# A change to a kernel

A Trainium2 kernel in raw Bass. Each change is traced through the code before it is run; then its result is given, and at the end why.

## The inputs

From the reference program:

~~~python
kernel_name = 'mk_sandwich_d1_jaxref_r8_b0f2b5'
~~~

The reference program's inputs, by name, type and shape:

~~~text
L0_attn_x: float32 [8, 256, 256]
L0_attn_Wq: float32 [256, 256]
L0_attn_Wk: float32 [256, 64]
L0_attn_Wv: float32 [256, 64]
L0_attn_Wo: float32 [256, 256]
L0_attn_b_out: float32 [256]
L0_ffn_w_router: float32 [8, 256]
L0_ffn_wg: float32 [8, 640, 256]
L0_ffn_wu: float32 [8, 640, 256]
L0_ffn_wd: float32 [8, 256, 640]
L0_ffn_sg: float32 [2, 640, 256]
L0_ffn_su: float32 [2, 640, 256]
L0_ffn_sd: float32 [2, 256, 640]
~~~

## The kernel

This version passes the check below. Parts that the changes do not touch are left out, as marked.

~~~python
from contextlib import ExitStack
import concourse.bass as bass
from concourse import mybir
F32 = mybir.dt.float32
F32R = mybir.dt.float32r
BF16 = mybir.dt.bfloat16
U32 = mybir.dt.uint32
ALU = mybir.AluOpType
ACT = mybir.ActivationFunctionType
AXX = mybir.AxisListType.X
P = 128
NB = 8
NT = 16
NG = 8
NE = 8
IC = 5
TG = 4
BLK = 256
NK = (2 * NT * P + NE * (BLK - 1)) // BLK
SUB = 2 * NK
DENSE = TG * IC
LAST = DENSE + IC * NK
NC = LAST + DENSE
PIECES = ((0, 2), (2, 4), (4, 5))
EPS = 1e-5
LEAD = 7
START = -18
LAG = 16
EARLY = 55
JOIN = 64
LAST4 = NT - 4
SCALE = 8 ** -0.5
FRONT = {"f_stats": -95, "f_dev": -93, "f_norm": -88, "f_turn": -85, "f_turned": -85, "f_qkv": -78, "f_taken": -79, "f_rope":
         -74, "f_first": -69, "f_second": -68, "f_third": -66, "q1": -57, "q1_out": -57, "q0": -54, "q0_out": -56, "k": -49,
         "k_out": -50}
FRONT0 = {"f_stats": -102, "f_dev": -93, "f_norm": -88, "f_turn": -85, "f_turned": -85, "f_qkv": -78, "f_taken": -79, "f_rope":
          -75, "f_first": -69, "f_second": -68, "f_third": -66, "q1": -59, "q1_out": -59, "q0": -56, "q0_out": -58, "k": -51,
          "k_out": -51}
FRONT1 = {"f_stats": -102, "f_dev": -93, "f_norm": -88, "f_turn": -85, "f_turned": -85, "f_qkv": -78, "f_taken": -79, "f_rope":
          -75, "f_first": -69, "f_second": -68, "f_third": -66, "q1": -57, "q1_out": -57, "q0": -54, "q0_out": -56, "k": -49,
          "k_out": -49}
BACK = {"b_turn": 46, "b_turned": 46, "b_out": 53, "b_taken": 53, "b_stats": 54, "b_dev": 55, "b_add": 59, "b_stats2": 61,
        "b_dev2": 61, "b_norm2": 65, "b_turn2": 70, "b_high": 70, "b_low": 71, "b_route": 75, "b_kept": 75}
ORDER = "a 2 b x s0 d l s1 s2 m0 v W V w t m1 m2 T s3 m3"
PICKS = ((0, 14), (14, 2))
TAILS = (2, 2, 2, 3, 1, 3, 1, 2, 2, 2, 2, 2, 2, 2)
RANK, TOKEN, ROWS0 = 11, 18, 19.0
PICK = {3: [(0, 0)], 4: [(0, 1)], 5: [(0, 2), (0, 3), (0, 4)], 6: [(0, 5), (0, 6)], 7: [(0, 7), (0, 8)], 8: [(0, 9), (1, 0), (1,
        1), (1, 2), (1, 3), (1, 4), (1, 5), (1, 6), (1, 7), (1, 8)], 9: [(1, 9)]}
CHOOSE = {9: [0, 1, 2], 10: [3, 4], 11: [5, 6, 7, 8], 12: [9, 10, 11, 12], 13: [13, 14, 15], 14: [16, 17], 15: [18], 16: [19],
          17: [20], 18: [21, 22]}
def sequence(c):
    return 0 if c < DENSE else 1 + (c - DENSE) // IC if c < LAST else NK + 1
def plan():
# ... lines 55 to 58 left out
    halves, turns, turned, pairs, divided = [], [], [], [], []
    def sides(n):
        for b in range(NB):
            for stages, lag in (((FRONT0, FRONT1)[b] if b < 2 else FRONT, LAG), (BACK, 16)):
                for what, at in stages.items():
                    for T in range(2):
                        if n == max(32 * b + at + lag * T, 4 * START):
                            out.append((what, 2 * b + T))
    def step(n):
        firsts = ahead.get(n, [])
        for o in ORDER.split():
            if o == "2" and 0 <= n < 64:
                out.append(("pass2", n))
            if o == "x" and 0 <= n < 64:
                out.append(("exp", n))
            if o == "a":
                out.extend(("early", k) for k in firsts)
            if o == "d":
                out.extend(("tops", k) for k in firsts)
            if o == "b":
                out.extend(("late", k) for k in firsts)
            if o == "l":
                out.extend(("lates", k) for k in firsts)
            if o == "w" and 0 <= n - 2 < 64:
                out.append(("weigh", n - 2))
            if o == "W" and 0 <= n - 2 < 64 and n % 2:
                out.append(("weighed", (n - 2) // 2))
                pairs.append((n - 2) // 2)
            if o == "v":
                out.extend(("back", k) for k in pairs)
                divided.extend(pairs)
                pairs.clear()
            if o == "V":
                out.extend(("divide", k) for k in divided)
                divided.clear()
            if o == "m0":
                for k in firsts:
                    if k % 4 == 3:
                        out.append(("neg", k // 4, 0))
                        halves.append([k // 4, 1])
            if o in ("m1", "m2", "m3"):
                for h in halves[:1]:
                    if h[1] == int(o[1]):
                        out.append(("neg", h[0], h[1]))
                        h[1] += 1
                        if h[1] == 4:
                            turns.append(halves.pop(0)[0])
            if o == "t":
                out.extend(("turn", m) for m in turns)
                turned.extend(turns)
                turns.clear()
            if o == "T":
                out.extend(("turned", m) for m in turned)
                turned.clear()
            if o[0] == "s":
                sides(4 * n + int(o[1]))
# ... lines 115 to 170 left out
def banks(stages):
    use, after, lates, pair, count, ring = {}, {}, {}, {}, [0] * 8, [3, 4, 5, 6]
    for s in stages:
        if s[0] == "ring":
            ring = list(s[1])
        elif s[0] in ("f_turn", "f_qkv", "q0", "q1", "k", "early", "late", "turn", "back", "b_turn", "b_out", "b_turn2", "b_route"):
            n = 2 if s[0] == "late" else 1
            b = min((b for b in ring if b + n - 1 in ring), key=lambda b: max(ring.index(b + m) for m in range(n)))
            wide = max(pair.get(b + m, 0) for m in range(n))
# ... lines 180 to 198 left out
        elif s[0] in ("xt", "rank", "token"):
# ... lines 200 to 207 left out
class Waits:
    def __init__(self, eng):
        self.eng, self.known = eng, {}
    def wait_ge(self, sem, value):
        if value > self.known.get(sem, 0):
            self.eng.wait_ge(sem, value)
            self.known[sem] = value
def build(nc, x, wqkv, wo, bout, wr, wsh, wa, wb, wc, rope, cf32, cbf, crf, out):
    ctx = ExitStack()
    with ctx:
        def sem(name):
            return ctx.enter_context(nc.semaphore(name))
        def sb(name, shape, dt, stack=ctx):
            return stack.enter_context(nc.sbuf_tensor(name, shape, dt))
        PS = ctx.enter_context(nc.psum_tensor("PS", [P, 4096], F32))
        def bank(b, lo=0, hi=512):
            return PS[:, 512 * b + lo:512 * b + hi]
        X1 = sb("X1", [P, NT, 256], F32)
        XH = sb("XH", [P, 2, NT * P], F32R)
        XL = sb("XL", [P, 2, NT * P], F32R)
        RAW = sb("RAW", [P, 3840], F32)
        BN = sb("BN", [P, 51, 6], F32)
        MV = sb("MV", [P, 51, 2], F32)
        VE = sb("VE", [P, 48], F32)
        RS = sb("RS", [P, 48], F32)
        mhalf = sb("mhalf", [P, 1], F32)
        CF = sb("CF", [P, 512], F32)
        identf = CF[:, 0:128]
        LT = CF[:, 128:192]
# ... lines 237 to 241 left out
        CR = sb("CR", [P, 256], BF16)
        EW = sb("EW", [P, NT, 2 * NE], F32)
        ES = sb("ES", [P, NT, NE], F32)
        CMB = sb("CMB", [P, NT, NE], F32)
        CTX = sb("CTX", [P, 2, 2, 256], F32)
        CTT = sb("CTT", [P, 2, 256], F32)
        YY = sb("YY", [P, 2, 256], F32)
        BO = sb("BO", [P, 256], F32)
        WO = sb("WO", [P, 2, 256], F32)
        WRF = sb("WRF", [P, 16], F32)
        WRX = sb("WRX", [P, 2, 2, 8], F32R)
        BB = sb("BB", [1, 3, 256], BF16)
        BR = sb("BR", [1, 2, 256], F32)
        B3 = sb("B3", [3, 256], BF16)
        ones3 = sb("ones3", [3, 128], BF16)
        att = ExitStack()
        def ab(name, shape, dt):
            return sb(name, shape, dt, att)
        QC = ab("QC", [P, 2, 32, 64], BF16)
        KC = ab("KC", [P, 2, NG, 2, 64], BF16)
        WQ = ab("WQ", [P, 2, 384], F32)
        ROPE = ab("ROPE", [P, 2, 16], F32)
        XN = ab("XN", [P, 2, 256], F32)
        XNT = ab("XNT", [P, 2, 256], F32)
        RQ = ab("RQ", [P, 2, 384], F32)
        RA = ab("RA", [P, 2, 320], F32)
        RB = ab("RB", [P, 2, 320], F32)
        RR = ab("RR", [P, 2, 320], F32)
        RT = ab("RT", [P, 2, 320], F32)
        QT = ab("QT", [P, 3, 16, 256], BF16)
        KT = ab("KT", [P, 3, NG, 256], BF16)
        VZ = ab("VZ", [P, 4, 2, 4, 96], F32)
        YC = ab("YC", [P, 2, 256], F32)
        RC = ab("RC", [P, 2, 8], F32)
        NMT = ab("NMT", [48, 2, 256], BF16)
        NM = ab("NM", [P, 2, 2, 16], F32)
        NR = ab("NR", [P, 2, 16], F32)
        NBF = ab("NBF", [P, 2, 48], BF16)
        PF = ab("PF", [P, 3, 1536], F32)
        CB = ab("CB", [P, 2 * 128], BF16)
# ... lines 282 to 284 left out
        WH = [sb("WH0", [P, 3840], F32R)]
        WL = [sb("WL0", [P, 3840], F32R)]
        SS = sb("SS", [P, 2, 512], F32)
        HF = sb("HF", [P, 2, 512], F32)
        HH = sb("HH", [P, 4, 512], F32R)
        HL = sb("HL", [P, 4, 512], F32R)
        ACC = sb("ACC", [P, NT, 256], F32)
        early = ExitStack()
        RK = sb("RK", [P, 3, 1024], F32, early)
        E46 = sb("E46", [P, 2 * NT, SUB], BF16, early)
        OHV = sb("OHV", [P, 2 * NT, 2, SUB], BF16, early)
        ALO = sb("ALO", [P, 2 * NT, P], BF16, early)
        early.close()
        late = ExitStack()
        YG = sb("YG", [P, NT - 1, 2, 256], F32, late)
# ... lines 300 to 302 left out
        SG = sb("SG", [P, 3, 128], F32)
        SM = sb("SM", [P, 2, 16], F32)
        SELB = sb("SELB", [P, NT, NE], BF16)
        CNT = sb("CNT", [P, 8], F32)
        C64 = sb("C64", [P, 64], F32)
        NBK = sb("NBK", [P, 8], F32)
        BASE = sb("BASE", [P, 8], F32)
        END = sb("END", [P, 8], F32)
        SL = sb("SL", [P, NT, NE], F32)
        EQ = sb("EQ", [P, NT, NE], F32)
        SAB = sb("SAB", [P, 2, NT], F32)
        SUMS = sb("SUMS", [P, NT], F32)
        WAB = sb("WAB", [P, 2, NT], F32)
        SIDX = sb("SIDX", [P, 2 * NT], U32)
        LOU = sb("LOU", [P, 2, 2 * NT], U32)
        LOF = sb("LOF", [P, 2, 2 * NT], F32)
        IDS = sb("IDS", [P, 2 * SUB], F32)
        XIDX = sb("XIDX", [P, SUB], U32)
        GE = sb("GE", [P, NK, NE], F32)
        EB = sb("EB", [P, NK], F32)
        WIDX = sb("WIDX", [P, NK], U32)
        XG = sb("XG", [P, 2, 2, 256], F32)
        XGH = sb("XGH", [P, 2, 512], F32R)
        XGL = sb("XGL", [P, 2, 512], F32R)
        YO = sb("YO", [P, 2, 2, 256], F32)
        XN2 = nc.dram_tensor("xn2", (NT * P, 256), F32, kind="Internal").ap()
        YS = nc.dram_tensor("ys", (SUB * P, 256), F32, kind="Internal").ap()
        full = [sem(f"full{b}") for b in range(8)]
        free = [sem(f"free{b}") for b in range(8)]
        d_x = [sem(f"d_x{b}") for b in range(NB)]
        d_nm = [sem(f"d_nm{a}") for a in range(2)]
        d_cf, d_wq, d_rp, d_cb, d_wo, d_bo, d_wr, d_cr, d_out = (
            sem(n) for n in ("d_cf", "d_wq", "d_rp", "d_cb", "d_wo", "d_bo", "d_wr", "d_cr", "d_out"))
# ... lines 336 to 340 left out
        dn4, l_acc = sem("dn4"), sem("l_acc")
        zero = sem("zero")
        wo_s, wo_c, d_b3 = sem("wo_s"), sem("wo_c"), sem("d_b3")
        f_st, f_mv, f_ve, f_rs, f_xn = (sem(n) for n in ("f_st", "f_mv", "f_ve", "f_rs", "f_xn"))
        b_st, b_mv, b_ve, b_rs, b_x1 = (sem(n) for n in ("b_st", "b_mv", "b_ve", "b_rs", "b_x1"))
        c_st, c_mv, c_ve, c_rs, c_x2, c_xh = (sem(n) for n in ("c_st", "c_mv", "c_ve", "c_rs", "c_x2", "c_xh"))
        o_st, o_mv, o_ve, o_rs, o_n, o_y = (sem(n) for n in ("o_st", "o_mv", "o_ve", "o_rs", "o_n", "o_y"))
# ... lines 348 to 357 left out
        use, after, lates = banks(stages)
        def wide(mask, k):
            return mask.unsqueeze(1).broadcast_to([P, k, 128])
        def parts_of(i):
            T = i % 2
            r = RQ[:, T, :]
            return (T, r, VZ[:, (i // 2) % 4, T, :, :].rearrange("p a (m x) -> p a m x", x=48), r[:, 320:384].rearrange("p (a m d) -> p a m d", m=2, d=8),
                    RR[:, i % 2, :].rearrange("p (h d) -> p h d", d=8),
                    RT[:, i % 2, :].rearrange("p (h d) -> p h d", d=8),
                    QC[:, T, :, :].rearrange("p h (s d) -> p h s d", d=8),
                    KC[:, T, :, :, :].rearrange("p h u (s d) -> p h u s d", d=8))
        def wide_of(c):
            return 256 if DENSE <= c < LAST else 512
        def mixed(e, c):
            if 0 <= c:
                b, k = use["up", c] if wide_of(c) == 256 else use["up", c, 1]
                e.wait_ge(free[b], k)
        def read(e, key):
            if key in use:
                b, k = use[key]
                e.wait_ge(free[b], k)
        def made(e, key):
            if key in use:
                b, k = use[key]
                e.wait_ge(full[b], k)
        block = ctx.enter_context(nc.Block())
        @block.tensor
        def _(eng):
            e = Waits(eng)
            def mm(o, l, r, start, stop=True):
                return eng.matmul(o, l, r, start=start, stop=stop, skip_group_check=True)
            def take(key):
                b, k = use[key]
                e.wait_ge(free[b], k - 1)
                e.wait_ge(n_m, after.get(key, 0))
                return b
            def half_turn(key, src, idn):
                c = take(key)
                for k in range(2):
                    t = eng.transpose(bank(c, 128 * k, 128 * k + 128), src[:, 128 * k:128 * k + 128], idn)
                t.then_inc(full[c], 1)
            def side(n, a, lo, hi):
                return KT[64 * a:64 * a + 64, n // 8 % 3, n % 8, lo:hi]
            def heads(n, a, lo, hi):
                g = n % 8
                return QT[64 * a:64 * a + 64, n // 8 % 3, 2 * g:2 * g + 2, lo:hi]
            def tops(k, c, a):
                for j in range(2):
                    at = 256 * j + 128 * a
                    t = mm(bank(c, at, at + 128), heads(k, a, 0, 128)[:, j, :], side(k, a, 0, 128), False)
                return t
            def turned(n):
                for T in range(2):
                    read(e, ("q0", 2 * (n // 8) + T))
                    read(e, ("q1", 2 * (n // 8) + T))
                    read(e, ("k", 2 * (n // 8) + T))
            def early(k):
                turned(k)
                c = take(("early", k))
                mm(bank(c).rearrange("p (a t) -> p a t", a=4), ident, wide(maskn, 4), True, False)
                if k < LEAD:
                    tops(k, c, 0).then_inc(top0, 1)
                    e.wait_ge(top0, k + 1)
                    tops(k, c, 1).then_inc(full[c], 1)
# ... lines 422 to 452 left out
            def weigh(n):
                b, g = n // 8, n % 8
                h, m = n // 2, n % 2
                e.wait_ge(zeroed, 2 * n + 2)
                e.wait_ge(v_1, 2 * b + 2)
                if m == 0:
                    e.wait_ge(ev, h)
                for kb in range(2):
                    for r in range(4):
                        j, a = r // 2, r % 2
                        at = 1024 + 256 * a + 128 * j if kb else 512 * a + 256 * j
                        n_q = 128 if kb else 256
                        o = PS[32 * r:32 * r + 32, 512 * 7 + 128 * kb:512 * 7 + 256]
                        t = mm(o, VZ[:, b % 4, kb, g // 2, 32 * m:32 * m + 32], PF[:, n % 3, at:at + n_q],
                               m + kb == 0, m == 1 and kb == 1)
                t.then_inc(pv, 1)
            def spread(key, ready, src):
                i = key[1]
                e.wait_ge(ready, i + 1)
                e.wait_ge(d_cb, 16)
                c = take(key)
                o = bank(c).bitcast(BF16)
                for n in range(8):
                    t = eng.transpose(o[:, 128 * n:128 * n + 128], src(n), ident)
                t.then_inc(full[c], 1)
# ... lines 478 to 528 left out
            def ranks():
                e.wait_ge(picked[0], 10)
                e.wait_ge(picked[1], 10)
                e.wait_ge(d_cr, 16)
                c = take(("rank", 0))
                mm(bank(c, 0, 128), CR[:, 0:128], SELB[:, :, :], True)
                for t in range(NT - 1):
                    mm(bank(c, 8 * t + 8, 128).rearrange("p (t e) -> p t e", e=8), CR[:, 128:256],
                       SELB[:, t, :].unsqueeze(1).broadcast_to([P, NT - 1 - t, NE]), False)
                for t in range(NT):
                    m = mm(bank(c, 128, 136), CR[:, 128:256], SELB[:, t, :], False)
                m.then_inc(full[c], 1)
            def tokens():
                e.wait_ge(rt, 20)
                c = take(("token", 0))
                for j in range(2 * NT):
                    m = mm(bank(c, 0, 2 * SUB), ALO[:, j, :], OHV[:, j, :, :].rearrange("p v s -> p (v s)"), j == 0, j == 2 * NT - 1)
                m.then_inc(full[c], 1)
            def turn_block(k):
                e.wait_ge(d_xg[k % 2], 32 * (k // 2 + 1))
                c = take(("xt", k))
                for q in range(2):
                    for h in range(2):
                        at = 256 * h + 128 * q
                        t = eng.transpose(bank(c, at, at + 128), XG[:, k % 2, q, 128 * h:128 * h + 128], identf)
                t.then_inc(full[c], 1)
            for s in stages:
                what, i = s[0], s[1]
                if what == "f_turn":
                    e.wait_ge(f_xn, i + 1)
                    e.wait_ge(d_cf, 16)
                    half_turn(s, XN[:, i % 2, :], identf)
                elif what == "f_qkv":
                    read(e, ("f_turn", i))
                    e.wait_ge(d_wq, 16)
                    c = take(s)
                    for k in range(2):
                        t = mm(bank(c, 0, 384), XNT[:, i % 2, 128 * k:128 * k + 128], WQ[:, k, :], k == 0, k == 1)
                    t.then_inc(full[c], 1)
                elif what in ("q0", "q1"):
                    m = int(what[1])
# ... lines 570 to 576 left out
                elif what == "turn":
# ... lines 578 to 580 left out
                    for T in range(2):
                        t = eng.transpose(o[0:48, 128 * T:128 * T + 128], NBF[:, T, :], ident)
                    t.then_inc(full[c], 1)
                elif what == "pass2":
                    pass2(i)
                elif what == "weigh":
                    weigh(i)
                elif what == "back":
                    e.wait_ge(ev, i + 1)
                    half_turn(s, YC[:, i % 2, :], identf)
                elif what == "b_turn":
                    for k in range(4):
                        read(e, ("back", 4 * (i // 2) + k))
                    half_turn(s, CTX[:, i // 2 % 2, i % 2, :], identf)
                elif what == "b_out":
                    read(e, ("b_turn", i))
                    e.wait_ge(wo_c, 2)
                    e.wait_ge(d_b3, 48)
                    c = take(s)
                    mm(bank(c, 0, 256), ones3[:, :], B3[:, :], True, False)
                    for k in range(2):
                        t = mm(bank(c, 0, 256), CTT[:, i % 2, 128 * k:128 * k + 128], WO[:, k, :], False, k == 1)
                    t.then_inc(full[c], 1)
                elif what == "b_turn2":
                    e.wait_ge(c_x2, i + 1)
                    half_turn(s, YY[:, i % 2, :], identf)
                elif what == "b_route":
# ... lines 608 to 610 left out
                    for k in range(2):
                        for a in (XH, XL):
                            t = mm(bank(c, 0, 16), a[:, k, 128 * i:128 * i + 128], WRX[:, k, :, :].rearrange("p a e -> p (a e)"),
                                   k == 0 and a is XH, k == 1 and a is XL)
                    t.then_inc(full[c], 1)
                elif what == "up":
                    up(i)
# ... lines 618 to 627 left out
        @block.scalar
        def _(eng):
            e = Waits(eng)
            eng.dma_start(CF[:, :], cf32).then_inc(d_cf, 16)
            eng.dma_start(WQ[:, :, :], wqkv.rearrange("(k p) n -> p k n", p=P)).then_inc(d_wq, 16)
            def copy(o, i):
                return eng.activation(o, i, ACT.Copy)
            for s in stages:
                what, i = s[0], s[1]
                made_by = {"f_turned": "f_turn", "f_taken": "f_qkv", "q0_out": "q0", "q1_out": "q1", "k_out": "k", "turned": "turn",
                           "b_turned": "b_turn", "b_taken": "b_out", "b_high": "b_turn2", "b_kept": "b_route", "xt": "xt"}.get(what)
                if made_by:
                    c, k = use[made_by, i]
                if what == "f_turned":
                    made(e, ("f_turn", i))
                    made(e, ("f_qkv", i - 2))
                    copy(XNT[:, i % 2, :], bank(c, 0, 256)).then_inc(free[c], 1)
                elif what == "f_taken":
                    made(e, ("f_qkv", i))
                    e.wait_ge(r_a, i - 1)
                    e.wait_ge(v_1, i - 1)
                    copy(RQ[:, i % 2, :], bank(c, 0, 384)).then_inc(free[c], 1)
                elif what in ("q0_out", "q1_out"):
                    b, T, m = i // 2, i % 2, int(what[1])
                    made(e, (what[0:2], i))
                    e.wait_ge(scored, 16 * (b - 2))
                    copy(QT[:, b % 3, 8 * m:8 * m + 8, 128 * T:128 * T + 128],
                         bank(c).bitcast(BF16).rearrange("p (n t) -> p n t", t=128)).then_inc(free[c], 1)
                elif what == "k_out":
                    b, T = i // 2, i % 2
                    kv = bank(c).bitcast(BF16).rearrange("p (n t) -> p n t", t=128)
                    made(e, ("k", i))
                    e.wait_ge(scored, 16 * (b - 2))
                    copy(KT[:, b % 3, :, 128 * T:128 * T + 128], kv).then_inc(free[c], 1)
                elif what == "turned":
                    made(e, ("turn", i))
                    for a in range(2):
                        e.wait_ge(d_nm[a], 16 * (i - 1))
                    copy(NMT[:, i % 2, :], bank(c, 0, 128).bitcast(BF16)[0:48, :]).then_inc(free[c], 1)
                elif what == "exp":
                    e.wait_ge(scored, 2 * i + 2)
                    e.wait_ge(pv, i - 2)
                    eng.activation(PF[:, i % 3, :], PS[:, 0:1536], ACT.Exp, scale=SCALE).then_inc(expd, 1)
                elif what == "weighed":
                    h = i
                    e.wait_ge(pv, 2 * h + 2)
                    made(e, ("back", h - 2))
                    copy(YC[:, h % 2, :], bank(7, 0, 256)).then_inc(ev, 1)
                elif what == "b_turned":
                    made(e, ("b_turn", i))
                    made(e, ("b_out", i - 2))
                    copy(CTT[:, i % 2, :], bank(c, 0, 256)).then_inc(free[c], 1)
                elif what == "b_taken":
                    made(e, ("b_out", i))
# ... lines 682 to 737 left out
        def _(eng):
            e = Waits(eng)
            def normed(o, src, i):
                return eng.tensor_scalar(o, src, MV[:, i, 0:1], RS[:, i:i + 1], ALU.subtract, ALU.mult)
            def rope_part(i):
                T, r, vb, v, R, Rt, Q, K = parts_of(i)
                qk = r[:, 0:320].rearrange("p (h x d) -> p h x d", x=2, d=4)
                C = ROPE[:, T, 0:8].unsqueeze(1).broadcast_to([P, 40, 8])
                S = ROPE[:, T, 8:16].unsqueeze(1).broadcast_to([P, 40, 8]).rearrange("p h (x d) -> p h x d", d=4)
                rb = RB[:, T, :].rearrange("p (h x d) -> p h x d", x=2, d=4)
                read(e, ("f_qkv", i))
                e.wait_ge(d_rp, 16)
                eng.tensor_tensor(RA[:, T, :].rearrange("p (h d) -> p h d", d=8), r[:, 0:320].rearrange("p (h d) -> p h d", d=8), C, ALU.mult)
                eng.tensor_tensor(rb[:, :, 0, :], qk[:, :, 1, :], S[:, :, 0, :], ALU.mult)
                eng.tensor_tensor(rb[:, :, 1, :], qk[:, :, 0, :], S[:, :, 1, :], ALU.mult).then_inc(r_a, 1)
            def first(i):
                T, r, vb, v, R, Rt, Q, K = parts_of(i)
                e.wait_ge(r_a, i + 1)
                eng.tensor_tensor(RR[:, T, :], RA[:, T, :], RB[:, T, :], ALU.add).then_inc(r_r, 1)
                e.wait_ge(r_r, i + 1)
                e.wait_ge(zero, 5)
                made(e, ("q0", i - 2))
                made(e, ("q1", i - 2))
                eng.tensor_copy(Q[:, :, 0:3, :], R[:, 0:32, :].unsqueeze(2).broadcast_to([P, 32, 3, 8])).then_inc(q_1, 1)
            def second(i):
                T, r, vb, v, R, Rt, Q, K = parts_of(i)
                made(e, ("k", i - 2))
                eng.tensor_copy(K[:, :, :, 1:6:2, :], R[:, 32:40, :].unsqueeze(2).unsqueeze(3).broadcast_to([P, 8, 2, 3, 8])).then_inc(k_1, 1)
                e.wait_ge(q_1, i + 1)
                eng.tensor_tensor(Rt[:, 0:32, :], R[:, 0:32, :], Q[:, :, 0, :], ALU.subtract).then_inc(q_2, 1)
                e.wait_ge(k_1, i + 1)
                eng.tensor_tensor(Rt[:, 32:40, :], R[:, 32:40, :], K[:, :, 0, 1, :], ALU.subtract).then_inc(k_2, 1)
            def third(i):
                T, r, vb, v, R, Rt, Q, K = parts_of(i)
                e.wait_ge(q_2, i + 1)
                eng.tensor_copy(Q[:, :, 3:5, :], Rt[:, 0:32, :].unsqueeze(2).broadcast_to([P, 32, 2, 8])).then_inc(q_3, 1)
                e.wait_ge(k_2, i + 1)
                eng.tensor_copy(K[:, :, :, 2:5:2, :], Rt[:, 32:40, :].unsqueeze(2).unsqueeze(3).broadcast_to([P, 8, 2, 2, 8])).then_inc(k_3, 1)
                e.wait_ge(q_3, i + 1)
                eng.tensor_tensor(Q[:, :, 5, :], Rt[:, 0:32, :], Q[:, :, 3, :], ALU.subtract).then_inc(q_4, 1)
                e.wait_ge(k_3, i + 1)
                eng.tensor_tensor(K[:, :, :, 0, :], Rt[:, 32:40, :].unsqueeze(2).broadcast_to([P, 8, 2, 8]), K[:, :, :, 2, :],
                                  ALU.subtract).then_inc(k_4, 1)
# ... lines 781 to 812 left out
            def divide(k):
                b, a = k // 4, k % 4
                c = use["back", k][0]
                src = bank(c, 0, 256).rearrange("p (t h x) -> p t h x", t=2, x=16)
                made(e, ("back", k))
                read(e, ("back", k - 1))
                eng.reciprocal(RC[:, :, :], src[:, :, :, 8]).then_inc(sums, 1)
                made(e, ("b_turn", 2 * b - 3))
                e.wait_ge(sums, k + 1)
                eng.tensor_tensor(CTX[:, b % 2, :, 64 * a:64 * a + 64].rearrange("p t (h d) -> p t h d", d=8), src[:, :, :, 0:8],
                                  RC[:, :, :].unsqueeze(3).broadcast_to([P, 2, 8, 8]), ALU.mult).then_inc(free[c], 1)
# ... lines 824 to 968 left out
            def up(c):
                n = wide_of(c)
                b, k = use["up", c] if n == 256 else use["up", c, 1]
                if n == 256:
                    e.wait_ge(silu, c - DENSE + 1)
                else:
                    read(e, ("up", c, 0))
                e.wait_ge(full[b], k)
                e.wait_ge(h_hi, c - 1)
                e.wait_ge(h_lo, c - 1)
                eng.tensor_tensor(HF[:, c % 2, 0:n], SS[:, c % 2, 0:n], bank(b, 512 - n, 512) if n == 256 else bank(b),
                                  ALU.mult).then_inc(free[b], 1)
            def combine(c):
                tg = (c if c < DENSE else c - LAST) // IC
                e.wait_ge(dn, c + 1)
                for q in range(4):
# ... lines 985 to 992 left out
                    if q % 2:
                        t.then_inc(free[b], 1)
            def mix(i):
                tg, q = i // 4, i % 4
                b, k = use["down", IC * tg, 4 + q // 2]
                e.wait_ge(free[b], k)
                e.wait_ge(rt, 23)
                e.wait_ge(d_yg[i], 32)
                for k in range(2):
                    e.wait_ge(ymix, 2 * i + k)
                    eng.scalar_tensor_tensor(out=ACC[:, i, :], in0=YG[:, i % (NT - 1), k, :], scalar=WAB[:, k, i:i + 1], in1=ACC[:, i, :],
                                             op0=ALU.mult, op1=ALU.add).then_inc(ymix, 1)
            for s in stages:
                what, i = s[0], s[1]
                if what == "f_stats":
                    e.wait_ge(d_x[i // 2], 16)
                    eng.bn_stats(BN[:, i, :], X1[:, i, :]).then_inc(f_st, 1)
                elif what == "f_dev":
                    e.wait_ge(f_st, i + 1)
                    eng.bn_aggr(MV[:, i, :], BN[:, i, :]).then_inc(f_mv, 1)
                elif what == "f_norm":
                    e.wait_ge(f_rs, i + 1)
                    made(e, ("f_turn", i - 2))
                    normed(XN[:, i % 2, :], X1[:, i, :], i).then_inc(f_xn, 1)
                elif what == "f_rope":
                    rope_part(i)
                elif what == "f_first":
# ... lines 1020 to 1042 left out
                elif what == "b_stats2":
                    e.wait_ge(b_x1, i + 1)
                    eng.bn_stats(BN[:, 32 + i, :], X1[:, i, :]).then_inc(c_st, 1)
                elif what == "b_dev2":
                    e.wait_ge(c_st, i + 1)
# ... lines 1048 to 1083 left out
                elif what == "o_stats":
                    q = i % 4
                    b, k = use["down", LAST + IC * (i // 4), 4 + q // 2]
                    e.wait_ge(free[b], k)
                    eng.bn_stats(BN[:, i, :], ACC[:, i, :]).then_inc(o_st, 1)
                    e.wait_ge(o_st, i + 1)
                    eng.bn_aggr(MV[:, i, :], BN[:, i, :]).then_inc(o_mv, 1)
                elif what == "last":
                    t = i - LAST4
                    b = use["down", NC - IC, 4 + t // 2][0]
                    if t % 2 == 0:
                        e.wait_ge(dn4, t // 2 + 1)
                        for u in range(2):
                            e.wait_ge(ymix, 2 * (i + u) + 2)
                            eng.tensor_tensor(ACC[:, i + u, :], bank(b, 256 * u, 256 * u + 256), ACC[:, i + u, :], ALU.add).then_inc(l_acc, 1)
                    e.wait_ge(l_acc, t + 1)
                    eng.bn_stats(BN[:, i, :], ACC[:, i, :]).then_inc(o_st, 1)
                    e.wait_ge(o_st, i + 1)
                    eng.bn_aggr(MV[:, i, :], BN[:, i, :]).then_inc(o_mv, 1)
                elif what == "finish":
                    e.wait_ge(o_rs, i + 1)
                    normed(ACC[:, i, :], ACC[:, i, :], i).then_inc(o_n, 1)
                    if i == NT - 1:
                        e.wait_ge(o_n, i + 1)
                        e.wait_ge(o_y, i)
                        eng.tensor_tensor(X1[:, i, :], X1[:, i, :], ACC[:, i, :], ALU.add).then_inc(o_y, 1)
        @block.gpsimd
        def _(eng):
            e = Waits(eng)
            eng.memset(mhalf[:, :], -0.5).then_inc(zero, 1)
            eng.memset(QC[:, :, :, 48:64], 0.0).then_inc(zero, 1)
            eng.memset(KC[:, :, :, :, 48:64], 0.0).then_inc(zero, 1)
            e.wait_ge(zero, 3)
            eng.memset(KC[:, :, :, :, 48:51], 1.0).then_inc(zero, 1)
            eng.memset(VZ[:, :, :, :, :], 0.0).then_inc(zero, 1)
            e.wait_ge(zero, 5)
            eng.memset(VZ[:, :, :, :, :].rearrange("p b k a (m x) -> p (b k a m) x", x=48)[:, :, 8:9], 1.0).then_inc(zero, 1)
            e.wait_ge(zero, 6)
            eng.memset(ones3[:, :], 1.0).then_inc(zero, 1)
            e.wait_ge(zero, 7)
            def deviation(i, ve, rs, k):
                eng.tensor_scalar(VE[:, i:i + 1], MV[:, i, 1:2], EPS, None, ALU.add, ALU.bypass).then_inc(ve, 1)
                e.wait_ge(ve, k + 1)
                eng.tensor_tensor(RS[:, i:i + 1], VE[:, i:i + 1], mhalf[:, :], ALU.pow).then_inc(rs, 1)
            def weights(q, k):
                lo, hi = PIECES[k]
                e.wait_ge(w_idx, 1)
                e.wait_ge(w_lo, IC * (q - 1) + hi)
                eng.indirect_dma_start(RAW[:, 768 * lo:768 * hi], None, (wa, wb, wc)[k],
                                       bass.IndirectOffsetOnAxis(ap=WIDX[:, q - 1:q], axis=0)).then_inc(d_raw[k], 16)
            def block_rows(k):
                e.wait_ge(rt, 21)
                for t in range(2):
                    e.wait_ge(d_xn[t], 16 * NT // 2)
                if k >= 2:
                    made(e, ("xt", k - 2))
                for q in range(2):
                    eng.indirect_dma_start(XG[:, k % 2, q, :], None, XN2,
                                           bass.IndirectOffsetOnAxis(ap=XIDX[:, 2 * k + q:2 * k + q + 1], axis=0)).then_inc(d_xg[k % 2], 16)
            def results(i):
                e.wait_ge(d_ys[0], 16 * ((NK + 1) // 2))
                e.wait_ge(d_ys[1], 16 * (NK // 2))
                e.wait_ge(dn, LAST)
                if i == NT - 1:
                    e.wait_ge(ymix, 2)
                for k in range(2):
                    eng.indirect_dma_start(YG[:, i % (NT - 1), k, :], None, YS,
                                           bass.IndirectOffsetOnAxis(ap=SIDX[:, NT * k + i:NT * k + i + 1], axis=0)).then_inc(d_yg[i], 16)
            def causal(n):
                e.wait_ge(expd, n + 1)
                for o in (PF[:, n % 3, 0:1024].rearrange("p (h t) -> p h t", t=256)[:, :, 0:128],
                          PF[:, n % 3, 1024:1536].rearrange("p (h t) -> p h t", t=128)):
                    eng.affine_select(out=o, in_=o, pattern=[[0, 4], [1, 128]], base=0, channel_multiplier=-1,
                                      compare_op=ALU.is_ge, fill=0.0).then_inc(zeroed, 1)
            for s in stages:
# ... lines 1159 to 1193 left out
                elif what == "finish" and i < NT - 1:
                    e.wait_ge(o_n, i + 1)
                    eng.tensor_tensor(X1[:, i, :], X1[:, i, :], ACC[:, i, :], ALU.add).then_inc(o_y, 1)
        @block.sync
        def _(eng):
            e = Waits(eng)
            def load_x(b):
                eng.dma_start(X1[:, 2 * b:2 * b + 2, :],
                              x[256 * b:256 * b + 256, :].rearrange("(t p) d -> p t d", p=P)).then_inc(d_x[b], 16)
            load_x(0)
            eng.dma_start(ROPE[:, :, :], rope).then_inc(d_rp, 16)
            eng.dma_start(CB[:, :].bitcast(mybir.dt.uint16), cbf).then_inc(d_cb, 16)
            for b in range(1, NB):
                load_x(b)
            eng.dma_start(WO[:, :, :], wo.rearrange("(k p) n -> p k n", p=P)).then_inc(d_wo, 16)
            eng.dma_start(BO[:, :], bout).then_inc(d_bo, 16)
            eng.dma_start(WRF[:, :], wr).then_inc(d_wr, 16)
            eng.dma_start(CR[:, :].bitcast(mybir.dt.uint16), crf).then_inc(d_cr, 16)
            def shared(j, q):
                for k, (lo, hi) in enumerate(PIECES):
                    if q:
                        e.wait_ge(w_lo, IC * (q - 1) + hi)
                    eng.dma_start(RAW[:, 768 * lo:768 * hi], wsh[j, :, 768 * lo:768 * hi]).then_inc(d_sh[k], 16)
            shared(0, 0)
            for s in stages:
                what, i = s[0], s[1]
                if what == "turned":
                    b, h = i // 2, i % 2
                    read(e, ("turn", i))
                    for a in range(2):
                        eng.dma_start(QT[64 * a + 48:64 * a + 51, b % 3, 8 * h:8 * h + 8, :],
                                      NMT[24 * a:24 * a + 24, i % 2, :]).then_inc(d_nm[a], 16)
                elif what == "prepare" and i == 4:
                    e.wait_ge(wo_c, 7)
                    for r in range(3):
                        eng.dma_start(B3[r:r + 1, :], BB[:, r, :]).then_inc(d_b3, 16)
                elif what == "b_norm2":
                    e.wait_ge(c_x2, i + 1)
                    eng.dma_start(XN2[128 * i:128 * i + 128, :], YY[:, i % 2, :]).then_inc(d_xn[i % 2], 16)
                elif what == "down" and DENSE <= i < LAST and i % IC == IC - 1:
                    q = sequence(i) - 1
                    b, k = use["down", i - IC + 1, 4 + sequence(i) % 2]
                    e.wait_ge(free[b], k)
                    eng.dma_start(YS[BLK * q:BLK * q + BLK, :].rearrange("(q p) d -> p q d", p=P),
                                  YO[:, q % 2, :, :]).then_inc(d_ys[q % 2], 16)
                elif what == "split" and i == NK and s[2] == 4:
                    shared(1, NK + 1)
                elif what == "finish":
                    e.wait_ge(o_y, i + 1)
                    eng.dma_start(out[128 * i:128 * i + 128, :], X1[:, i, :]).then_inc(d_out, 16)
            eng.wait_ge(d_out, 16 * NT)
def _constants():
# ... lines 1246 to 1249 left out
    rope = np.concatenate([c, c, -s, s], 1).astype(np.float32)
    rope = np.ascontiguousarray(rope.reshape(2, 128, 16).transpose(1, 0, 2))
# ... lines 1252 to 1256 left out
    cf[:, 321:353] = np.tile(np.arange(16), 2)
# ... lines 1258 to 1263 left out
    def bits(a):
        return (np.ascontiguousarray(a.astype(np.float32)).view(np.uint32) >> 16).astype(np.uint16)
    return rope, cf, bits(cb), bits(cr)
def kernel(L0_attn_x, L0_attn_Wq, L0_attn_Wk, L0_attn_Wv, L0_attn_Wo, L0_attn_b_out, L0_ffn_w_router,
# ... lines 1268 to 1271 left out
    rope, cf, cb, cr = _constants()
# ... lines 1273 to 1278 left out
    routed = wffn[2:].reshape(8 * 128, 3840)
    data = {
        "x": np.asarray(L0_attn_x).reshape(2048, 256),
        "wqkv": np.concatenate([np.asarray(L0_attn_Wq), np.asarray(L0_attn_Wk), np.asarray(L0_attn_Wv)], 1),
        "wo": np.asarray(L0_attn_Wo).reshape(4, 2, 4, 8, 256).transpose(0, 2, 1, 3, 4).reshape(256, 256),
        "bout": np.broadcast_to(np.asarray(L0_attn_b_out)[None, :], (128, 256)),
        "wr": np.asarray(L0_ffn_w_router).T.reshape(2, 128, 8).transpose(1, 0, 2).reshape(128, 16),
# ... lines 1286 to 1296 left out
    for name, a in data.items():
        a = np.ascontiguousarray(a)
        arrays["in_" + name] = a
        args.append(nc.dram_tensor("in_" + name, a.shape, mybir.dt.from_np(a.dtype), kind="ExternalInput").ap())
    args.append(nc.dram_tensor("out_0", (2048, 256), F32, kind="ExternalOutput").ap())
# ... lines 1302 to 1305 left out
~~~

## The check

Each version is built for the chip and then run in the instruction-level simulator with its race detector on. The run must end, and the outputs must be finite and agree with the reference within bounds. A version can fail by a data race, a semaphore race, a deadlock, NaN or inf, wrong values, a read of memory that it has not written, or a refusal by the build. The simulator fills memory that was never written with NaN and refuses most reads of bytes that still belong to an earlier tile. The race detector takes semaphore waits and drains, with what follows from them, as order. Queue order serves between TensorE's matmuls and transposes, except in the row-tile case below; on another engine it does not order a compute instruction's write after an earlier compute instruction's read, whatever the distance. It also counts as data races, when nothing orders them, two engines on one PSUM bank and 32-partition quadrant, reads included; two matmuls from different row tiles of one tiling mode into one bank and quadrant; and two Pool instructions in which different Q7 cores both read or both write the same 16 partitions, the cores being counted from each operand's start partition. A wait on an engine's compute instruction covers its earlier compute instructions. Most reads of SBUF or PSUM bytes last written under another tensor's name are refused, padding included.

## Change 1, to the kernel above

~~~diff
--- before.py
+++ after.py
@@ -30,13 +30,13 @@
 JOIN = 64
 LAST4 = NT - 4
 SCALE = 8 ** -0.5
-FRONT = {"f_stats": -95, "f_dev": -93, "f_norm": -88, "f_turn": -85, "f_turned": -85, "f_qkv": -78, "f_taken": -79, "f_rope":
+FRONT = {"f_stats": -95, "f_dev": -93, "f_qkv": -78, "f_taken": -79, "f_rope":
          -74, "f_first": -69, "f_second": -68, "f_third": -66, "q1": -57, "q1_out": -57, "q0": -54, "q0_out": -56, "k": -49,
          "k_out": -50}
-FRONT0 = {"f_stats": -102, "f_dev": -93, "f_norm": -88, "f_turn": -85, "f_turned": -85, "f_qkv": -78, "f_taken": -79, "f_rope":
+FRONT0 = {"f_stats": -102, "f_dev": -93, "f_qkv": -78, "f_taken": -79, "f_rope":
           -75, "f_first": -69, "f_second": -68, "f_third": -66, "q1": -59, "q1_out": -59, "q0": -56, "q0_out": -58, "k": -51,
           "k_out": -51}
-FRONT1 = {"f_stats": -102, "f_dev": -93, "f_norm": -88, "f_turn": -85, "f_turned": -85, "f_qkv": -78, "f_taken": -79, "f_rope":
+FRONT1 = {"f_stats": -102, "f_dev": -93, "f_qkv": -78, "f_taken": -79, "f_rope":
           -75, "f_first": -69, "f_second": -68, "f_third": -66, "q1": -57, "q1_out": -57, "q0": -54, "q0_out": -56, "k": -49,
           "k_out": -49}
 BACK = {"b_turn": 46, "b_turned": 46, "b_out": 53, "b_taken": 53, "b_stats": 54, "b_dev": 55, "b_add": 59, "b_stats2": 61,
@@ -64,6 +64,7 @@
                     for T in range(2):
                         if n == max(32 * b + at + lag * T, 4 * START):
                             out.append((what, 2 * b + T))
+    out.append(("mean", 0))
     def step(n):
         firsts = ahead.get(n, [])
         for o in ORDER.split():
@@ -173,7 +174,7 @@
     for s in stages:
         if s[0] == "ring":
             ring = list(s[1])
-        elif s[0] in ("f_turn", "f_qkv", "q0", "q1", "k", "early", "late", "turn", "back", "b_turn", "b_out", "b_turn2", "b_route"):
+        elif s[0] in ("mean", "f_qkv", "q0", "q1", "k", "early", "late", "turn", "back", "b_turn", "b_out", "b_turn2", "b_route"):
             n = 2 if s[0] == "late" else 1
             b = min((b for b in ring if b + n - 1 in ring), key=lambda b: max(ring.index(b + m) for m in range(n)))
             wide = max(pair.get(b + m, 0) for m in range(n))
@@ -212,7 +213,7 @@
         if value > self.known.get(sem, 0):
             self.eng.wait_ge(sem, value)
             self.known[sem] = value
-def build(nc, x, wqkv, wo, bout, wr, wsh, wa, wb, wc, rope, cf32, cbf, crf, out):
+def build(nc, x, xt, wqkv, wo, bout, wr, wsh, wa, wb, wc, rope, cf32, cbf, crf, out):
     ctx = ExitStack()
     with ctx:
         def sem(name):
@@ -261,8 +262,7 @@
         KC = ab("KC", [P, 2, NG, 2, 64], BF16)
         WQ = ab("WQ", [P, 2, 384], F32)
         ROPE = ab("ROPE", [P, 2, 16], F32)
-        XN = ab("XN", [P, 2, 256], F32)
-        XNT = ab("XNT", [P, 2, 256], F32)
+        mean = ab("mean", [P, P], F32)
         RQ = ab("RQ", [P, 2, 384], F32)
         RA = ab("RA", [P, 2, 320], F32)
         RB = ab("RB", [P, 2, 320], F32)
@@ -289,6 +289,7 @@
         HH = sb("HH", [P, 4, 512], F32R)
         HL = sb("HL", [P, 4, 512], F32R)
         ACC = sb("ACC", [P, NT, 256], F32)
+        XT = ACC[:, :, :].rearrange("p (k t) c -> p k (t c)", k=2)
         early = ExitStack()
         RK = sb("RK", [P, 3, 1024], F32, early)
         E46 = sb("E46", [P, 2 * NT, SUB], BF16, early)
@@ -341,7 +342,9 @@
         dn4, l_acc = sem("dn4"), sem("l_acc")
         zero = sem("zero")
         wo_s, wo_c, d_b3 = sem("wo_s"), sem("wo_c"), sem("d_b3")
-        f_st, f_mv, f_ve, f_rs, f_xn = (sem(n) for n in ("f_st", "f_mv", "f_ve", "f_rs", "f_xn"))
+        f_st, f_mv, f_ve, f_rs = (sem(n) for n in ("f_st", "f_mv", "f_ve", "f_rs"))
+        d_xt = [sem(f"d_xt{b}") for b in range(NB)]
+        centred = sem("centred")
         b_st, b_mv, b_ve, b_rs, b_x1 = (sem(n) for n in ("b_st", "b_mv", "b_ve", "b_rs", "b_x1"))
         c_st, c_mv, c_ve, c_rs, c_x2, c_xh = (sem(n) for n in ("c_st", "c_mv", "c_ve", "c_rs", "c_x2", "c_xh"))
         o_st, o_mv, o_ve, o_rs, o_n, o_y = (sem(n) for n in ("o_st", "o_mv", "o_ve", "o_rs", "o_n", "o_y"))
@@ -554,16 +557,20 @@
                 t.then_inc(full[c], 1)
             for s in stages:
                 what, i = s[0], s[1]
-                if what == "f_turn":
-                    e.wait_ge(f_xn, i + 1)
-                    e.wait_ge(d_cf, 16)
-                    half_turn(s, XN[:, i % 2, :], identf)
-                elif what == "f_qkv":
-                    read(e, ("f_turn", i))
+                if what == "mean":
+                    e.wait_ge(zero, 1)
                     e.wait_ge(d_wq, 16)
                     c = take(s)
                     for k in range(2):
-                        t = mm(bank(c, 0, 384), XNT[:, i % 2, 128 * k:128 * k + 128], WQ[:, k, :], k == 0, k == 1)
+                        t = mm(bank(c, 0, 384), mean[:, :], WQ[:, k, :], k == 0, k == 1)
+                    t.then_inc(full[c], 1)
+                elif what == "f_qkv":
+                    e.wait_ge(centred, 1)
+                    read(e, ("mean", 0))
+                    e.wait_ge(d_xt[i // 2], 16)
+                    c = take(s)
+                    for k in range(2):
+                        t = mm(bank(c, 0, 384), XT[:, k, 128 * i:128 * i + 128], WQ[:, k, :], k == 0, k == 1)
                     t.then_inc(full[c], 1)
                 elif what in ("q0", "q1"):
                     m = int(what[1])
@@ -628,25 +635,22 @@
         @block.scalar
         def _(eng):
             e = Waits(eng)
+            eng.dma_start(WQ[:, :, :], wqkv.rearrange("(k p) n -> p k n", p=P)).then_inc(d_wq, 16)
             eng.dma_start(CF[:, :], cf32).then_inc(d_cf, 16)
-            eng.dma_start(WQ[:, :, :], wqkv.rearrange("(k p) n -> p k n", p=P)).then_inc(d_wq, 16)
             def copy(o, i):
                 return eng.activation(o, i, ACT.Copy)
             for s in stages:
                 what, i = s[0], s[1]
-                made_by = {"f_turned": "f_turn", "f_taken": "f_qkv", "q0_out": "q0", "q1_out": "q1", "k_out": "k", "turned": "turn",
+                made_by = {"f_taken": "f_qkv", "q0_out": "q0", "q1_out": "q1", "k_out": "k", "turned": "turn",
                            "b_turned": "b_turn", "b_taken": "b_out", "b_high": "b_turn2", "b_kept": "b_route", "xt": "xt"}.get(what)
                 if made_by:
                     c, k = use[made_by, i]
-                if what == "f_turned":
-                    made(e, ("f_turn", i))
-                    made(e, ("f_qkv", i - 2))
-                    copy(XNT[:, i % 2, :], bank(c, 0, 256)).then_inc(free[c], 1)
-                elif what == "f_taken":
+                if what == "f_taken":
                     made(e, ("f_qkv", i))
+                    e.wait_ge(f_rs, i + 1)
                     e.wait_ge(r_a, i - 1)
                     e.wait_ge(v_1, i - 1)
-                    copy(RQ[:, i % 2, :], bank(c, 0, 384)).then_inc(free[c], 1)
+                    eng.activation(RQ[:, i % 2, :], bank(c, 0, 384), ACT.Copy, scale=RS[:, i:i + 1]).then_inc(free[c], 1)
                 elif what in ("q0_out", "q1_out"):
                     b, T, m = i // 2, i % 2, int(what[1])
                     made(e, (what[0:2], i))
@@ -1004,16 +1008,17 @@
                                              op0=ALU.mult, op1=ALU.add).then_inc(ymix, 1)
             for s in stages:
                 what, i = s[0], s[1]
-                if what == "f_stats":
+                if what == "mean":
+                    c = use[s][0]
+                    made(e, s)
+                    for k in range(2):
+                        eng.tensor_tensor(WQ[:, k, :], WQ[:, k, :], bank(c, 0, 384), ALU.subtract).then_inc((centred, free[c])[k], 1)
+                elif what == "f_stats":
                     e.wait_ge(d_x[i // 2], 16)
                     eng.bn_stats(BN[:, i, :], X1[:, i, :]).then_inc(f_st, 1)
                 elif what == "f_dev":
                     e.wait_ge(f_st, i + 1)
                     eng.bn_aggr(MV[:, i, :], BN[:, i, :]).then_inc(f_mv, 1)
-                elif what == "f_norm":
-                    e.wait_ge(f_rs, i + 1)
-                    made(e, ("f_turn", i - 2))
-                    normed(XN[:, i % 2, :], X1[:, i, :], i).then_inc(f_xn, 1)
                 elif what == "f_rope":
                     rope_part(i)
                 elif what == "f_first":
@@ -1110,7 +1115,8 @@
         @block.gpsimd
         def _(eng):
             e = Waits(eng)
-            eng.memset(mhalf[:, :], -0.5).then_inc(zero, 1)
+            eng.memset(mean[:, :], 1.0 / 256).then_inc(zero, 1)
+            eng.memset(mhalf[:, :], -0.5)
             eng.memset(QC[:, :, :, 48:64], 0.0).then_inc(zero, 1)
             eng.memset(KC[:, :, :, :, 48:64], 0.0).then_inc(zero, 1)
             e.wait_ge(zero, 3)
@@ -1200,11 +1206,16 @@
             def load_x(b):
                 eng.dma_start(X1[:, 2 * b:2 * b + 2, :],
                               x[256 * b:256 * b + 256, :].rearrange("(t p) d -> p t d", p=P)).then_inc(d_x[b], 16)
+            def load_xt(b):
+                eng.dma_start(XT[:, :, 256 * b:256 * b + 256],
+                              xt[:, 256 * b:256 * b + 256].rearrange("(k p) t -> p k t", p=P)).then_inc(d_xt[b], 16)
             load_x(0)
+            load_xt(0)
             eng.dma_start(ROPE[:, :, :], rope).then_inc(d_rp, 16)
             eng.dma_start(CB[:, :].bitcast(mybir.dt.uint16), cbf).then_inc(d_cb, 16)
             for b in range(1, NB):
                 load_x(b)
+                load_xt(b)
             eng.dma_start(WO[:, :, :], wo.rearrange("(k p) n -> p k n", p=P)).then_inc(d_wo, 16)
             eng.dma_start(BO[:, :], bout).then_inc(d_bo, 16)
             eng.dma_start(WRF[:, :], wr).then_inc(d_wr, 16)
@@ -1279,6 +1290,7 @@
     routed = wffn[2:].reshape(8 * 128, 3840)
     data = {
         "x": np.asarray(L0_attn_x).reshape(2048, 256),
+        "xt": np.asarray(L0_attn_x).reshape(2048, 256).T,
         "wqkv": np.concatenate([np.asarray(L0_attn_Wq), np.asarray(L0_attn_Wk), np.asarray(L0_attn_Wv)], 1),
         "wo": np.asarray(L0_attn_Wo).reshape(4, 2, 4, 8, 256).transpose(0, 2, 1, 3, 4).reshape(256, 256),
         "bout": np.broadcast_to(np.asarray(L0_attn_b_out)[None, :], (128, 256)),
~~~

### Trace

1. Hunks in order.
 - FRONT tables: drop f_norm, f_turn and f_turned.
 - plan: adds stage ("mean", 0).
 - banks: "mean" replaces f_turn as a claimer of a ring bank.
 - build: gains `xt`.
 - SBUF: XN and XNT leave the `att` stack (4096 B); `mean` [128,128] F32 enters (512 B). XT is a view of ACC.
 - Semaphores: f_xn leaves; d_xt[0..7] and centred arrive.
 - TensorE: "mean" multiplies `mean` by WQ; f_qkv reads XT.
 - ScalarE: WQ DMA first; f_taken scales by RS.
 - VectorE: subtracts the column mean from WQ; f_norm leaves.
 - Pool: memset of `mean` takes the first `zero` increment; mhalf has none.
 - Sync: load_xt for each block.
 - Host: adds "xt".

2. Algebra. `mean` is 1/256 everywhere, so two K=128 matmuls give the column mean of WQ on all 128 partitions. x·(W − colmean) equals (x − mean(x))·W, and f_taken multiplies by RS per token. The token is the output partition of the matmul, so `scale=RS[:, i:i + 1]` is the right [P,1] operand. The math is sound for q, k and v.

3. `zero` counts: mean 1, mhalf none, QC 2, KC 3, then the wait for 3; KC ones 4, VZ 5, VZ ones 6, ones3 7. The later totals are unchanged. Does mhalf still have order before `pow` on Pool? The wait for 7 precedes the stages and covers earlier Pool instructions. Closed.

4. The mean stage. TensorE waits `zero` 1 and `d_wq` 16, then writes 384 columns, 1536 B, inside one 2 KiB bank. VectorE waits full through `made(e, s)`; the k=0 subtraction increments centred and the k=1 one increments free[c]. TensorE f_qkv waits centred 1 and `read(e, ("mean", 0))`, so both halves of WQ are ready. Each subtraction takes one PSUM input and one SBUF input, which is legal. WQ is read by the matmuls before full rises, so the in-place write is ordered.

5. Removed waits. Gone are f_xn, d_cf in f_turn, VectorE's `f_rs` in f_norm, and the f_turn/f_turned bank waits. XN and XNT are gone, so their reuse waits guard nothing. f_taken gains `f_rs` i+1; RS comes from Pool after f_dev, whose stage (-93) precedes f_taken (-79), with Pool waiting on VectorE only. RQ reuse is still guarded by r_a and v_1. For i=0, 8 and 15 the f_rs values are 1, 9 and 16. No cycle shows in printed lines.

6. Arguments. "xt" follows "x" in `data`, and `build` takes x, xt in that order. Each load_xt(b) has shape [128, 2, 256] on both sides. For i=0 the read is columns 0:128, for i=15 columns 1920:2048, each covered by d_xt[i//2]. The values are right if the bytes survive.

7. Who else owns the bytes of XT? `ab` tensors sit on their own stack `att`, and WH, WL, SS, HF, HH, HL, ACC come after it. Does att stay allocated beneath ACC? Per partition, before att: X1, XH, XL 49152; RAW 15360; the rest of the printed tensors about 22436; together about 86948 B. att after the change: QC 8192, KC 4096, WQ 3072, ROPE 128, mean 512, RQ 3072, RA/RB/RR/RT 10240, QT 24576, KT 12288, VZ 12288, YC 2048, RC 64, NMT 1024, NM 256, NR 128, NBF 192, PF 18432, CB 512: 101120 B. WH through ACC: 15360 + 15360 + 4096 + 4096 + 8192 + 8192 + 16384 = 71680 B. YG is 30720, and the tensors from SG to YO are about 22144. The whole is over 312000 B, against 229376 B in an active trn2 partition (the Trainium skill's SBUF page, about 208 KiB usable). Without att the sum is about 211492 B, which fits. So att has to be released before WH, in the left-out lines 282 to 284, and the later tensors lie over it.

8. Where ACC then falls, in bytes from the att base: WH 0, WL 15360, SS 30720, HF 34816, HH 38912, HL 47104, ACC 55296 to 71680. In att: QT ends at 53888, KT 53888 to 66176, VZ 66176 to 78464. So ACC lies over KT and the head of VZ. Could an unseen tensor in lines 282 to 284 move ACC clear of att? It would have to start near 101120, about 45800 B higher, and the total of 211492 B would pass 257000 B. Not possible; a smaller shift still leaves ACC over VZ or PF, both live in attention.

9. Was the overlay safe before? ACC was touched only by combine and later stages, which belong to the shared and routed work. The change makes it live from the first DMAs until the last f_qkv, at 32·7 − 78 + 16 = 162, step 40. KT and VZ are live over the same period.

10. Run the bytes. XT block b occupies ACC tiles b and 8+b.
 - Block 0: 55296–56320 and 63488–64512, inside KT slots 0 and 2.
 - Block 3: 58368–59392 (KT slot 1) and 66560–67584 (VZ).
 - Block 7: 62464–63488 (KT slot 2) and 70656–71680 (VZ).
 Pool issues `eng.memset(VZ[:, :, :, :, :], 0.0)` after waiting only on its own `zero` 3. Sync issues load_xt(3) with no wait before it. Nothing orders the two writes of 66560–67584, whichever lands first.

11. Does a later wait cover them? PE waits for d_xt and for `zeroed` or v_1 separately, but neither DMA nor memset waits for the other. That pair stays unordered on every schedule. Further on, k_out for i=0 copies into KT[:, 0], 53888–57984, at stage −50, while f_qkv of block 1 (−46) still needs 56320–57344. So K data would also overwrite x there, under another tensor's name.

12. combine against f_qkv on ACC: combine waits `dn`, and its stage position is set in left-out lines of plan. EARLY is 55, past step 40, but this does not decide anything here.

13. Weighing. The in-place centring, the `zero` counts and the waits of the mean stage hold. The view XT puts live input in space shared with KT and VZ. The earliest fault is the unordered pair of the xt DMAs and Pool's VZ memset; the refused read under a foreign name and wrong values come behind it. The forecast is a data race. The remaining doubt is the unseen allocation lines.

Verdict before the run: it fails with a data race (chance of passing: 9 in 100).

### Result

The version failed with a data race.

~~~text
RaceCondition: Single-core race (core 0)
WRITE(ACC) without proper synchronization with prior op WRITE(VZ) which is Pool instruction #10, but this WRITE is only synchronized with Pool instructions through #4. The current op is SDMA packets on HWDGE queue of SP (qSPDynamicHW) engines 0,1,2,3,4,5,6,7,8,9,10,11,12,13,14,15 (#7 on engine 0).
Prior Instruction I-11313 :  PL Memset out=[dt.float32@VZ_set:[[3072, 128], [1, 3072]]] mode=Const constant=0  update:S[zero]++1
Current Instruction I-12381 :  SP DMACopy out=[dt.float32@ACC_set+512:[[4096, 128], [2048, 2], [1, 256]]] in=[dt.float32@in_xt_set+512:[[2048, 128], [262144, 2], [1, 256]]] queue=qSPDynamicHW mode=Copy oob_is_err=True cce_op=AluOpType.bypass single_packet=False ant_dge_precooked=True  update:S[d_xt2]+=16
~~~

## Trying a fix

Step 10 found it. The message names block 2 (`ACC_set+512`, `d_xt2`) instead of block 3: its second half, 65536 to 66560, already enters VZ at 66176. `update:S[zero]` is Pool's VZ memset. Lost beside it: the 4096 bytes of XN and XNT, and TensorE's `d_cf` wait.

~~~diff
--- before.py
+++ after.py
@@ -264,4 +264,5 @@
         ROPE = ab("ROPE", [P, 2, 16], F32)
         mean = ab("mean", [P, P], F32)
+        room = ab("room", [P, 896], F32)
         RQ = ab("RQ", [P, 2, 384], F32)
         RA = ab("RA", [P, 2, 320], F32)
@@ -280,4 +281,5 @@
         PF = ab("PF", [P, 3, 1536], F32)
         CB = ab("CB", [P, 2 * 128], BF16)
+        XT = ab("XT", [P, 2, NT * P], F32)
         ident = CB[:, 0:128]
         maskn = CB[:, 128:256]
@@ -290,5 +292,4 @@
         HL = sb("HL", [P, 4, 512], F32R)
         ACC = sb("ACC", [P, NT, 256], F32)
-        XT = ACC[:, :, :].rearrange("p (k t) c -> p k (t c)", k=2)
         early = ExitStack()
         RK = sb("RK", [P, 3, 1024], F32, early)
@@ -568,4 +569,5 @@
                     e.wait_ge(centred, 1)
                     read(e, ("mean", 0))
+                    e.wait_ge(d_cf, 16)
                     e.wait_ge(d_xt[i // 2], 16)
                     c = take(s)
~~~

XT gets its own bytes behind CB; `room` restores the old offsets, so WL stays clear of QT. `att` becomes 121088 bytes, below the 124544 that follow its base. The `d_cf` wait again covers `identf` in `back`. XT now lies under routing tensors such as EQ and XG, likely first written after the last `f_qkv`. An early write in left-out lines, or a hidden tensor, is the risk; passing looks likelier than not. Chance of passing: 72 in 100.

The patched version passed the check.

The pass shows that the check finds no fault with XT in the bytes behind CB; the patched version was not run on a chip. The patch cures the fault and makes `att` 16384 B larger than it was before change 1. The `room` and `d_cf` hunks were not run alone, so neither is proven. The `d_cf` wait makes each `f_qkv` wait for CF again; placed in `back`, it would order `identf` later. That the routing tensors over XT are written late rests on left-out lines and on the pass.

## Why change 1 failed

The deciding rule is that one tensor laid over another is safe only if the accesses of the two are ordered. The Trainium skill's overview calls unsynchronised access to the same memory a real hazard. Before the change the turned input had bytes in XNT that no other printed tensor of attention shared, and no printed line wrote ACC while attention's input was still being loaded.

A chip would be harmed: the memset can wipe x, or x can land in VZ's zeroes, and KT is overlaid too (not run).

The trace in hindsight. The forecast was right. Steps 7 to 10 decided it: the released `att`, the place of ACC, the overlap with VZ, and the load and memset with no wait between them. The sums 101120, 71680 and 211492 recount.

Step 11, "at stage −50", is false for i=0: block 0 uses FRONT0, where `k_out` is −51. Step 10's sample of blocks 0, 3 and 7 passes over the block that the message names.

Steps 7 and 8 infer the release from a sum, because lines 282 to 284 are left out; the result settles that doubt. Step 9's claim about who touches ACC rests on left-out lines. Step 5 lists the lost `d_cf` wait but does not ask who now orders `identf`. Step 7 lists the smaller `att` but does not ask what the 3584 B shift brings under WL. Step 11's KT overlay is a second fault in the same view; the patched version lacks it.

To carry over. When a change lets early data borrow a late buffer, place that buffer in bytes against the stacks released beneath it, and check that every access to a tensor on the same bytes is ordered with the borrowed reads and writes.
